# A change to a kernel

A Trainium2 kernel in Tile for eight cores. Each change is traced through the code before it is run; then its result is given, and at the end why.

## The inputs

From the reference program:

~~~python
kernel_name = 'mk_flamingo_gated_d1_seqx_r2_960585'
~~~

The reference program's inputs, by name, type and shape, before any split over the cores:

~~~text
x: bfloat16 [8, 512, 1024]
ctx_2048: bfloat16 [8, 512, 1024]
g_xattn: bfloat16 [1]
g_ffn: bfloat16 [1]
L0_xattn_ssm_kernel: bfloat16 [64, 1024]
L0_xattn_D: bfloat16 [64]
L0_ffn_G: bfloat16 [1024, 8]
L0_ffn_gate_w: bfloat16 [8, 128, 1024]
L0_ffn_up_w: bfloat16 [8, 128, 1024]
L0_ffn_down_w: bfloat16 [8, 1024, 128]
L0_ffn_lora_A: bfloat16 [8, 16, 1024]
L0_ffn_lora_B: bfloat16 [8, 1024, 16]
~~~

## The kernel

This version passes the check below.

~~~python
from concourse import bass, mybir
import concourse.tile as tile
from concourse.libnrt import (
    PhysicalAddress,
    TRN2_NUM_CORES_PER_NODE,
    get_dma_mask_from_physical,
    logical_to_physical_core_id,
)
BF = mybir.dt.bfloat16
F32 = mybir.dt.float32
ALU = mybir.AluOpType
ACTF = mybir.ActivationFunctionType
NB = 8
L = 1024
NK = 8
HC = 8
E = 8
GROUP = [list(range(8))]
def input_shard_spec():
    shard = ("core_a", "core_b", "hbm")
    return {
        "x": (None, shard, None),
        "ctx_2048": (None, shard, None),
        "L0_xattn_ssm_kernel": (shard, None),
        "L0_xattn_D": (shard,),
    }
def V(t, off, *dims):
    b = t[:]
    return bass.AP(b.tensor, b.offset + off, [b.ap[0], *[list(d) for d in dims]])
def D_(t, off, *dims):
    b = t[tuple(slice(None) for _ in t.shape)]
    return bass.AP(b.tensor, b.offset + off, [list(d) for d in dims])
NARM = 4 * TRN2_NUM_CORES_PER_NODE
def chip(arm):
    first = arm.logical - arm.logical % 8
    return [logical_to_physical_core_id(first + r, arm.node_id_4 & 1, trn_type="TRN2") for r in range(8)]
def to_root(arm):
    root = chip(arm)[0]
    me = arm.pa.phys
    return arm.logical % 8, root, get_dma_mask_from_physical(me, root)
def kernel(tc: tile.TileContext, ins: dict, outs: list) -> None:
    nc = tc.nc
    x, ctx = ins["x"], ins["ctx_2048"]
    ssm, Dv = ins["L0_xattn_ssm_kernel"], ins["L0_xattn_D"]
    out = outs[0]
    pid = nc.sync.partition_id()
    order = [2, 3, 4, 5, 6, 7, 0, 1]
    from contextlib import ExitStack
    with ExitStack() as st:
        const = st.enter_context(tc.sbuf_pool(name="const", bufs=1))
        xin = st.enter_context(tc.sbuf_pool(name="xin", bufs=1))
        tp_ = st.enter_context(tc.sbuf_pool(name="toep", bufs=1))
        rows = st.enter_context(tc.sbuf_pool(name="rows", bufs=2))
        scr = st.enter_context(tc.sbuf_pool(name="scr", bufs=3))
        kvp = st.enter_context(tc.sbuf_pool(name="kvp", bufs=2))
        small = st.enter_context(tc.sbuf_pool(name="small", bufs=3))
        ffn = st.enter_context(tc.sbuf_pool(name="ffn", bufs=2))
        x1p = st.enter_context(tc.sbuf_pool(name="x1p", bufs=3))
        rec = st.enter_context(tc.sbuf_pool(name="rec", bufs=1))
        ps_y = st.enter_context(tc.psum_pool(name="ps_y", bufs=2))
        ps_m = st.enter_context(tc.psum_pool(name="ps_m", bufs=2))
        ps_f = st.enter_context(tc.psum_pool(name="ps_f", bufs=4))
        ident = const.tile([128, 128], BF, name="ident")
        nc.gpsimd.memset(ident[:], 1.0)
        nc.gpsimd.affine_select(out=ident[:], in_=ident[:], pattern=[[-1, 128]], base=0,
                                channel_multiplier=1, compare_op=ALU.is_equal, fill=0.0)
        flip = const.tile([128, 128], BF, name="flip")
        nc.gpsimd.memset(flip[:], 1.0)
        nc.gpsimd.affine_select(out=flip[:], in_=flip[:], pattern=[[1, 128]], base=-127,
                                channel_multiplier=1, compare_op=ALU.is_equal, fill=0.0)
        ones = const.tile([128, 128], BF, name="ones")
        nc.gpsimd.memset(ones[:], 1.0 / L)
        cst = const.tile([128, 2], F32, name="cst")
        nhalf, euler = cst[:, 0:1], V(cst, 1, [0, E])
        nc.gpsimd.memset(nhalf, -0.5)
        nc.gpsimd.memset(cst[:, 1:2], 2.718281828459045)
        pieces = [(0, 0, L), (1, 0, L), (2, 0, 512), (2, 512, 512)] + [(3, c, 256) for c in range(0, L, 256)]
        in_sbuf = (2, 3)
        halved = [(3, 0), (3, 768)]
        nsem = len(pieces) + len(halved)
        lands = {}
        for i, (t, c0, w) in enumerate(pieces):
            if t in in_sbuf:
                land = rec.tile([128, 8, w], BF, name=f"land{i}")
                lands[t, c0] = i, land, land[:, 1:8, :]
            else:
                land = nc.dram_tensor(f"land{i}", [8, 8, 16, w], BF)
                lands[t, c0] = i, land, land[:, :, :, :]
        xt, ct, tt, S = {}, {}, {}, {}
        def spd(dma):
            if "sp" in S:
                tc.add_manual_dep(dma.ins, S["sp"].name, mybir.DependencyInfo(
                    mybir.DependencyClass.NoSync, mybir.DependencyReason.DATA), reason="load order")
            S["sp"] = dma.ins
        def load_rows(t, which="cx"):
            a, b = order[2 * t], order[2 * t + 1]
            for (src, d, nm) in ((ctx, ct, "ct"), (x, xt, "xt")):
                if nm[0] not in which:
                    continue
                tl = xin.tile([128, L], BF, name=f"{nm}{t}")
                if b == a + 1:
                    spd(nc.sync.dma_start(out=tl[:], in_=src[:, 8 * a:8 * a + 16, :].rearrange("b s l -> s b l")))
                else:
                    spd(nc.sync.dma_start(out=tl[0:64, :], in_=src[:, 8 * a:8 * a + 8, :].rearrange("b s l -> s b l")))
                    spd(nc.sync.dma_start(out=tl[64:128, :], in_=src[:, 8 * b:8 * b + 8, :].rearrange("b s l -> s b l")))
                d[t] = tl
        def load_toep(h):
            T = tp_.tile([128, L], BF, name=f"T{h}")
            if h == order[0]:
                nc.scalar.dma_start(out=T[:], in_=D_(ssm, h * L - 127, [1, 128], [1, L]))
            elif h == order[1]:
                spd(nc.sync.dma_start(out=T[:], in_=D_(ssm, h * L - 127, [1, 128], [1, L])))
            else:
                spd(nc.sync.dma_start(out=T[:], in_=D_(hpad, h * (L + 128) + 1, [1, 128], [1, L])))
            tt[h] = T
        hpad = nc.dram_tensor("hpad", [HC, 128 + L], BF)
        def pad_kernels():
            z = scr.tile([128, L], BF, name="scr")
            zero = const.tile([HC, 128], BF, name="zero")
            d8 = const.tile([HC, 1], BF, name="d8")
            nc.gpsimd.memset(zero[:], 0.0)
            nc.gpsimd.dma_start(out=z[0:HC, :], in_=ssm[:, :])
            nc.gpsimd.dma_start(out=d8[:], in_=D_(Dv, 0, [1, HC], [1, 1]))
            S["z"] = z, zero, d8
        def store_pad():
            z, zero, d8 = S["z"]
            nc.gpsimd.tensor_tensor(z[0:HC, 0:1], z[0:HC, 0:1], d8[:], ALU.add)
            nc.gpsimd.dma_start(out=hpad[:, 0:128], in_=zero[:])
            nc.gpsimd.dma_start(out=hpad[:, 128:], in_=z[0:HC, :])
        def fix_toep(h):
            T = tt[h]
            nc.gpsimd.affine_select(out=T[:, 0:128], in_=T[:, 0:128], pattern=[[1, 128]], base=-127,
                                    channel_multiplier=1, compare_op=ALU.is_ge, fill=0.0)
            return nc.vector.scalar_tensor_tensor(out=T[:, 0:128], in0=flip[:], scalar=Dbc[:, h:h + 1],
                                                  in1=T[:, 0:128], op0=ALU.mult, op1=ALU.add)
        gv = const.tile([128, 2], BF, name="gv")
        Dbc = const.tile([128, HC], BF, name="Dbc")
        tg = const.tile([128, 2], F32, name="tg")
        load_toep(order[0])
        nc.scalar.activation(tg[:, 0:1], nhalf, ACTF.Silu)
        def load_consts():
            pad_kernels()
            spd(nc.sync.dma_start(out=gv[:, 0:1], in_=D_(ins["g_xattn"], 0, [0, 128], [1, 1])))
            spd(nc.sync.dma_start(out=gv[:, 1:2], in_=D_(ins["g_ffn"], 0, [0, 128], [1, 1])))
        Wg = const.tile([128, NK, E * 128], BF, name="Wg")
        Wu = const.tile([128, NK, E * 128], BF, name="Wu")
        Wx = const.tile([128, NK, 144], BF, name="Wx")
        Wd = const.tile([128, E + 1, L], BF, name="Wd")
        lbn, lbT = (V(lands[3, 768][1], L * j, [128, 8], [1, 128]) for j in range(2))
        gw = ins["L0_ffn_gate_w"][:, :, :].rearrange("e f h -> (e f) h")
        uw = ins["L0_ffn_up_w"][:, :, :].rearrange("e f h -> (e f) h")
        la = ins["L0_ffn_lora_A"][:, :, :].rearrange("e r h -> (e r) h")
        def load_wx():
            spd(nc.sync.dma_start(out=Wx[:, :, 128:136], in_=ins["L0_ffn_G"][:, :].rearrange("(k p) e -> p k e", p=128)))
            spd(nc.sync.dma_start_transpose(out=Wx[:, :, 0:128], in_=la))
        def load_w(W, w, hf):
            spd(nc.sync.dma_start_transpose(out=W[:, :, hf * 512:hf * 512 + 512], in_=w[hf * 512:hf * 512 + 512, :]))
        def load_wd(hf):
            dw = ins["L0_ffn_down_w"][4 * hf:4 * hf + 4, :, :].rearrange("e h f -> (e h) f")
            b = Wd[:, 4 * hf:4 * hf + 4, :].rearrange("p e h -> p (e h)").unsqueeze(1)
            spd(nc.sync.dma_start_transpose(out=b, in_=dw))
        def load_lora_b():
            spd(nc.sync.dma_start(out=lbn, in_=ins["L0_ffn_lora_B"][:, :, :].rearrange("e (p q) r -> p e (q r)", p=128)))
        def prep_lora_b():
            lb2 = scr.tile([128, 8, 128], BF, name="scr")
            land = lands[3, 768][1]
            nc.gpsimd.tensor_copy(V(lb2, 0, [16, 8], [128, 8], [1, 16]), V(land, 0, [128, 8], [16, 8], [1, 16]))
            spd(nc.sync.dma_start_transpose(out=lbT, in_=lb2[:].rearrange("p q r -> p (q r)")))
        def place_lora_b():
            nc.scalar.copy(V(Wd, E * L, [8, 128], [1, 8]), V(lands[3, 768][1], L, [1, 128], [128, 8]))
        def load_xT(t):
            xT = xin.tile([128, NK, 128], BF, name=f"xT{t}")
            spd(nc.sync.dma_start_transpose(out=xT[:], in_=xt[t][:]))
            S["xT", t] = xT
        def wrap_k(t, h, eng, b0=0, b1=NK):
            kT = S["k", t]
            eng.tensor_copy(kT[:, h, b0:b1, 64:96], kT[:, h, b0:b1, 0:32])
        def k_rev(t):
            cr = S["cr", t] = scr.tile([128, L], BF, name="scr")
            nc.gpsimd.tensor_copy(V(cr, 0, [128, NK], [1, 128]), V(ct[t], 127, [128, NK], [-1, 128]))
        def k_rev0(h, b0, b1):
            if "cr0" not in S:
                S["cr0"] = scr.tile([128, L], BF, name="scr")
            o, i = (t[64 * h:64 * h + 64, :] for t in (S["cr0"], ct[0]))
            (nc.scalar.copy if h else nc.vector.tensor_copy)(
                bass.AP(o.tensor, o.offset + b0 * 128, [o.ap[0], [128, b1 - b0], [1, 128]]),
                bass.AP(i.tensor, i.offset + b0 * 128 + 127, [i.ap[0], [128, b1 - b0], [-1, 128]]))
        def k_T0(h, *cuts):
            if h == 0:
                S["k", 0] = rows.tile([128, 2, NK, 96], BF, name="kT")
            kT = S["k", 0]
            r = slice(64 * h, 64 * h + 64)
            ps = ps_m.tile([128, NK, 64], BF, name="m")
            for b0, b1 in cuts:
                for k in range(b0, b1):
                    nc.tensor.transpose(ps[:, k, :], S["cr0"][r, k * 128:(k + 1) * 128], ident[r, r])
                nc.scalar.copy(kT[:, h, b0:b1, 0:64], ps[:, b0:b1, :])
                if b1 < NK:
                    warm_pe(2)
        def k_T(t):
            kT = S["k", t] = rows.tile([128, 2, NK, 96], BF, name="kT")
            cr = S["cr", t]
            if t < 2:
                ps = ps_m.tile([128, NK, 128], BF, name="m")
                for k in range(NK):
                    nc.tensor.transpose(ps[:, k, :], cr[:, k * 128:(k + 1) * 128], ident[:])
                for h in range(2):
                    nc.scalar.copy(kT[:, h, :, 0:64], ps[:, :, h * 64:h * 64 + 64])
            else:
                for h in range(2):
                    spd(nc.sync.dma_start_transpose(out=kT[:, h, :, 0:64], in_=cr[h * 64:h * 64 + 64, :]))
        def k_wrap(t):
            for h in range(2):
                wrap_k(t, h, nc.gpsimd)
        def q_stats(t):
            xs = xt[t]
            stt = small.tile([128, 2, 6], F32, name="bst")
            mv = small.tile([128, 2], F32, name="mv")
            rs = small.tile([128, 1], F32, name="rs")
            for c in range(2):
                nc.vector.bn_stats(stt[:, c, :], xs[:, c * 512:(c + 1) * 512])
            nc.vector.bn_aggr(mv[:], stt[:])
            nc.gpsimd.tensor_scalar(rs[:], mv[:, 1:2], 1e-5, None, ALU.add)
            nc.gpsimd.tensor_tensor(rs[:], rs[:], nhalf, ALU.pow)
            nc.gpsimd.tensor_tensor(rs[:], rs[:], tg[:, 0:1], ALU.mult)
            S["st", t] = mv, rs
        def q_norm(t):
            mv, rs = S["st", t]
            qn = scr.tile([128, L], BF, name="scr")
            nc.vector.tensor_scalar(qn[:], xt[t][:], mv[:, 0:1], rs[:], ALU.subtract, ALU.mult)
            S["qn", t] = qn
        def q_T(t):
            qn = S["qn", t]
            qe = rows.tile([128, 2, NK, 128], BF, name="qe")
            if t < 2:
                ps2 = ps_m.tile([128, NK, 128], BF, name="m")
                for k in range(NK):
                    nc.tensor.transpose(ps2[:, k, :], qn[:, k * 128:(k + 1) * 128], ident[:])
            for h in range(2):
                if t < 2:
                    nc.scalar.copy(qe[:, h, :, 32:96], ps2[:, :, h * 64:h * 64 + 64])
                else:
                    spd(nc.sync.dma_start_transpose(out=qe[:, h, :, 32:96], in_=qn[h * 64:h * 64 + 64, :]))
            x1T = x1p.tile([128, NK, 128], BF, name="x1T")
            S["row", t] = qe, x1T
        def q_wrap(t):
            qe = S["row", t][0]
            for h in range(2):
                nc.gpsimd.tensor_copy(qe[:, h, :, 8:32], qe[:, h, :, 72:96])
                S["wrap", t] = nc.gpsimd.tensor_copy(qe[:, h, :, 96:128], qe[:, h, :, 32:64]).ins
        def kvm(i, b0=0, b1=NK):
            t, hh = divmod(i, 2)
            kT = S["k", t]
            if b0 == 0:
                S["kv", i] = kvp.tile([128, NK, 288], BF, name="kv")
            kv = S["kv", i]
            ko = hh * NK * 96 + b0 * 96
            n = b1 - b0
            nc.vector.tensor_tensor(V(kv, b0 * 288, [288, n], [64, 4], [1, 64]),
                                    V(kT, ko, [96, n], [0, 4], [1, 64]),
                                    V(kT, ko, [96, n], [8, 4], [1, 64]), ALU.mult)
            if b1 == NK:
                ko = hh * NK * 96
                nc.vector.tensor_tensor(V(kv, 256, [288, NK], [1, 32]),
                                        V(kT, ko, [96, NK], [1, 32]),
                                        V(kT, ko + 32, [96, NK], [1, 32]), ALU.mult)
        def conv(i, mid={}):
            T = tt[order[i]]
            kv = S["kv", i]
            ye = kvp.tile([128, NK, 4, 88], BF, name="ye")
            y4 = kvp.tile([128, NK, 32], BF, name="y4")
            for p in range(4):
                yb = ps_y.tile([128, 2, 256], F32, name="y")
                for d in range(2 * p + 2):
                    lhsT = T[:, d * 128:(d + 1) * 128]
                    if d <= 2 * p:
                        nc.tensor.matmul(yb[:], lhsT, kv[:, 2 * p - d:2 * p - d + 2, 0:256],
                                         start=d == 0, stop=False)
                    else:
                        nc.tensor.matmul(yb[:, 1, :], lhsT, kv[:, 0, 0:256], start=False, stop=True)
                nc.scalar.copy(V(ye, 2 * p * 352 + 24, [352, 2], [88, 4], [1, 64]),
                               V(yb, 0, [256, 2], [64, 4], [1, 64]))
                nc.scalar.copy(V(ye, 2 * p * 352 + 88, [352, 2], [88, 3], [1, 24]),
                               V(yb, 64 + 40, [256, 2], [64, 3], [1, 24]))
                if p in mid:
                    mid[p]()
            b4 = ps_m.tile([128, NK, 32], F32, name="m")
            for d in range(NK):
                nc.tensor.matmul(b4[:, d:NK, :], T[:, d * 128:(d + 1) * 128], kv[:, 0:NK - d, 256:288],
                                 start=d == 0, stop=d == NK - 1)
            nc.scalar.copy(y4[:], b4[:])
            S["y", i] = ye, y4
        def prod_y4(i, eng):
            t, hh = divmod(i, 2)
            qe = S["row", t][0]
            ye, y4 = S["y", i]
            Z = S["w", i] = kvp.tile([128, NK, 8, 64], BF, name="Z")
            eng.tensor_tensor(V(Z, 256, [512, NK], [32, 2], [1, 32]),
                              V(y4, 0, [32, NK], [0, 2], [1, 32]),
                              V(qe, hh * NK * 128 + 64, [128, NK], [32, 2], [1, 32]), ALU.mult)
        def prod_mul(i):
            t, hh = divmod(i, 2)
            qe = S["row", t][0]
            ye, y4 = S["y", i]
            qo = hh * NK * 128
            if ("w", i) not in S:
                prod_y4(i, nc.vector)
            Z = S["w", i]
            nc.vector.tensor_tensor(V(Z, 0, [512, NK], [64, 4], [1, 64]),
                                    V(ye, 24, [352, NK], [88, 4], [1, 64]),
                                    V(qe, qo + 32, [128, NK], [8, 4], [1, 64]), ALU.mult)
            nc.vector.tensor_tensor(V(Z, 320, [512, NK], [64, 3], [1, 64]),
                                    V(ye, 88 + 16, [352, NK], [80, 3], [1, 64]),
                                    V(qe, qo + 24, [128, NK], [-8, 3], [1, 64]), ALU.mult)
        def prod_sum(i):
            prod_sum1(i)
            prod_sum2(i)
        def prod_sum1(i):
            Z = S["w", i]
            nc.vector.tensor_tensor(V(Z, 0, [512, NK], [1, 256]), V(Z, 0, [512, NK], [1, 256]),
                                    V(Z, 256, [512, NK], [1, 256]), ALU.add)
        def prod_sum2(i):
            Z = S["w", i]
            nc.vector.tensor_tensor(V(Z, 256, [512, NK], [1, 128]), V(Z, 0, [512, NK], [1, 128]),
                                    V(Z, 128, [512, NK], [1, 128]), ALU.add)
            nc.vector.tensor_tensor(Z[:, :, 6, :], Z[:, :, 4, :], Z[:, :, 5, :], ALU.add)
            t, hh = divmod(i, 2)
            x1T = S["row", t][1]
            nc.vector.tensor_tensor(x1T[:, :, hh * 64:hh * 64 + 64], S["xT", t][:, :, hh * 64:hh * 64 + 64],
                                    S["w", i][:, :, 6, :], ALU.add)
        def prod(i):
            prod_mul(i)
            prod_sum(i)
        def ffn_pre(t):
            x1T = S["row", t][1]
            pre = S["pre", t] = scr.tile([128, L], BF, name="scr")
            nc.gpsimd.tensor_tensor(pre[:, 0:512], V(x1T, 0, [1, 512]), V(x1T, 512, [1, 512]), ALU.add)
            nc.gpsimd.tensor_tensor(pre[:, 512:768], pre[:, 0:256], pre[:, 256:512], ALU.add)
            nc.gpsimd.tensor_tensor(pre[:, 768:896], pre[:, 512:640], pre[:, 640:768], ALU.add)
        def ffn_mean(t):
            x1T = S["row", t][1]
            mean = ps_m.tile([128, 128], F32, name="m")
            nc.tensor.matmul(mean[:], ones[:], S["pre", t][:, 768:896], start=True, stop=True)
            xc = ffn.tile([128, NK, 128], BF, name="xc")
            nc.vector.tensor_tensor(xc[:], x1T[:], V(mean, 0, [0, NK], [1, 128]), ALU.subtract)
            S["xc", t] = xc
        def ffn_sq(t):
            sq = scr.tile([128, NK, 128], BF, name="scr")
            nc.scalar.activation(sq[:], S["xc", t][:], ACTF.Square)
            S["sq", t] = sq
        def ffn_ms(t):
            xc, sq = S["xc", t], S["sq", t]
            ms = ps_m.tile([128, 137], F32, name="m")
            for k in range(NK):
                nc.tensor.matmul(ms[:, 136:137], sq[:, k, :], ones[:, 0:1], start=k == 0, stop=k == NK - 1)
            for k in range(NK):
                nc.tensor.matmul(ms[:, 0:136], xc[:, k, :], Wx[:, k, 0:136], start=k == 0, stop=k == NK - 1)
            rstd = small.tile([128, 1], F32, name="rstd")
            nc.vector.tensor_scalar(rstd[:], ms[:, 136:137], 1e-5, None, ALU.add)
            nc.gpsimd.tensor_tensor(rstd[:], rstd[:], nhalf, ALU.pow)
            S["rstd", t] = ms, rstd
        def ffn_exp(t):
            ms, rstd = S["rstd", t]
            lg = small.tile([128, E], F32, name="lg")
            nc.vector.tensor_scalar(lg[:], ms[:, 128:136], rstd[:], None, ALU.mult)
            m8 = small.tile([128, 8], F32, name="m8")
            nc.vector.max(m8[:], lg[:])
            nc.vector.tensor_scalar(lg[:], lg[:], m8[:, 0:1], None, ALU.subtract)
            ex = small.tile([128, E], F32, name="ex")
            nc.gpsimd.tensor_tensor(ex[:], euler, lg[:], ALU.pow)
            S["ms", t] = ms, rstd, m8, ex
        def ffn_wr(t):
            ms, rstd, m8, ex = S["ms", t]
            sm = small.tile([128, 1], F32, name="sm")
            nc.vector.reduce_sum(sm[:], ex[:], axis=mybir.AxisListType.X)
            nc.vector.max(m8[:], ex[:])
            nc.vector.memset(m8[:, 2:8], -1.0)
            wr = small.tile([128, E], F32, name="wr")
            nc.vector.match_replace(wr[:], m8[:], ex[:], 0.0)
            nc.vector.tensor_tensor(wr[:], ex[:], wr[:], ALU.subtract)
            nc.vector.reciprocal(sm[:], sm[:])
            nc.vector.tensor_scalar(sm[:], sm[:], rstd[:], tg[:, 1:2], ALU.mult, ALU.mult)
            nc.vector.tensor_scalar(wr[:], wr[:], sm[:], None, ALU.mult)
            S["ffn", t] = S["row", t][1], S["xc", t], ms, rstd, wr
        def slot(e):
            return 4 if e == E else e + (e > 3)
        def ffn_gu(t, e0, n, between=None, now=True):
            x1T, xc, ms, rstd, wr = S["ffn", t]
            if e0 == 0:
                gd = ffn.tile([128, (E + 1) * 128], BF, name="gd")
                gT = ffn.tile([128, E + 1, 128], BF, name="gT")
                S["g", t] = x1T, gd, gT
            x1T, gd, gT = S["g", t]
            w = n * 128
            g = ps_f.tile([128, w], F32, name="f")
            u = ps_f.tile([128, w], F32, name="f")
            for k in range(NK):
                nc.tensor.matmul(g[:], xc[:, k, :], Wg[:, k, e0 * 128:e0 * 128 + w],
                                 start=k == 0, stop=k == NK - 1)
            if between:
                between()
            for k in range(NK):
                nc.tensor.matmul(u[:], xc[:, k, :], Wu[:, k, e0 * 128:e0 * 128 + w],
                                 start=k == 0, stop=k == NK - 1)
            S["gu", t, e0] = g, u
            if now:
                ffn_gd(t, e0, n)
        def ffn_gd(t, e0, n):
            x1T, xc, ms, rstd, wr = S["ffn", t]
            x1T, gd, gT = S["g", t]
            g, u = S["gu", t, e0]
            w = n * 128
            if e0 == 0:
                nc.vector.tensor_tensor(V(gd, slot(E) * 128, [16, 8], [1, 16]), V(ms, 0, [16, 8], [1, 16]),
                                        V(wr, 0, [1, 8], [0, 16]), ALU.mult)
            sg = ffn.tile([128, w], BF, name="sg")
            nc.scalar.activation(sg[:], g[:], ACTF.Silu, scale=rstd[:])
            for e in range(n):
                nc.vector.tensor_scalar(sg[:, e * 128:(e + 1) * 128], sg[:, e * 128:(e + 1) * 128],
                                        wr[:, e0 + e:e0 + e + 1], None, ALU.mult)
            nc.vector.tensor_tensor(gd[:, slot(e0) * 128:slot(e0) * 128 + w], u[:], sg[:], ALU.mult)
        def ffn_tp(t, es):
            x1T, gd, gT = S["g", t]
            s0, n = slot(es[0]), len(es)
            if t == 0:
                spd(nc.sync.dma_start_transpose(out=gT[:, s0:s0 + n, :], in_=gd[:, s0 * 128:(s0 + n) * 128]))
                return
            gp = (ps_m if t == 3 else ps_f).tile([128, 5, 128], BF, name="m" if t == 3 else "f")
            for j in range(n):
                nc.tensor.transpose(gp[:, j, :], gd[:, (s0 + j) * 128:(s0 + j + 1) * 128], ident[:])
            nc.scalar.copy(gT[:, s0:s0 + n, :], gp[:, 0:n, :])
        def ffn_o(t, c0, w, es=(0, 1, 2, 3, E, 4, 5, 6, 7), o=None):
            x1T, gd, gT = S["g", t]
            if o is None:
                o = ps_f.tile([128, w], F32, name="f")
                for k in range(w // 128 if t == 3 else 0):
                    nc.tensor.matmul(o[:, k * 128:(k + 1) * 128], x1T[:, c0 // 128 + k, :], ident[:],
                                     start=k == 0, stop=False)
            for e in es:
                nc.tensor.matmul(o[:], gT[:, slot(e), :], Wd[:, e, c0:c0 + w],
                                 start=e == 0 and t < 3, stop=e == 7)
            return o
        def x1_rows(t):
            x1T = S["row", t][1]
            spd(nc.sync.dma_start_transpose(out=xt[t][:].rearrange("p (k l) -> p k l", k=NK),
                                            in_=x1T[:].rearrange("p k s -> p (k s)")))
        def ffn_out(t, c0, w, o, eng):
            dst = lands[t, c0][1][:, 0, :] if t in in_sbuf else ct[t][:, c0:c0 + w]
            if eng == nc.gpsimd:
                nc.scalar.copy(dst, o[:])
                eng.tensor_tensor(dst, dst, xt[t][:, c0:c0 + w], ALU.add)
            elif eng == nc.scalar:
                eng.copy(dst, o[:])
            elif t == 3:
                eng.tensor_copy(dst, o[:])
            else:
                eng.tensor_tensor(dst, o[:], xt[t][:, c0:c0 + w], ALU.add)
            if t in in_sbuf:
                send(t, dst, c0, w)
        def send(t, ob, c0, w):
            slot, land, dest = lands[t, c0]
            parts = [(slot, 0, 128)]
            if (t, c0) in halved:
                parts = [(slot, 0, 64), (len(pieces) + halved.index((t, c0)), 64, 128)]
            if "cc" not in S:
                S["cc"] = st.enter_context(tc.collective(
                    replica_groups=GROUP, shared_outs=[d for _, _, d in lands.values()], sems=nsem + 1))
                for sig in S["cc"].barrier_signals:
                    tc.add_manual_dep(sig, S["gate"].name, mybir.DependencyInfo(
                        mybir.DependencyClass.NoSync, mybir.DependencyReason.DATA), reason="after the last transpose")
            cc = S["cc"]
            own = 1 if t in in_sbuf else 0
            for arm in tc.SwitchCoreId([mybir.EngineType.Pool], n=NARM):
                me, root, mask = to_root(arm)
                pa = PhysicalAddress.from_phys(root)
                for sem, p0, p1 in parts if me >= own else ():
                    to = land[p0:p1, me, :] if t in in_sbuf else land[:, me, :, :].rearrange("b s l -> s b l")
                    cc.remote_dma(to, ob[p0:p1, :], remote_sem=cc.sems[sem], pid=pa.pnc, routing_id=pa.rid,
                                  dma_engine_mask=mask, local_sem=cc.sems[nsem] if t == 3 else None)
                if t == 3 and c0 + w == L and me >= own:
                    mine = [lands[k][1][:, 0, :] for k in lands if k[0] == 3]
                    sent = len(mine) + sum(k[0] == 3 for k in halved)
                    cc.wait_inc(cc.sems[nsem], sent * bin(mask).count("1"),
                                acquire_for_writing=mine, block_collective=True)
                if me == 0:
                    total = sum(bin(get_dma_mask_from_physical(q, root)).count("1") for q in chip(arm)[own:])
                    for sem, p0, p1 in parts:
                        cc.wait_inc(cc.sems[sem], total, acquire=[land[p0:p1, 1:8, :] if t in in_sbuf else dest])
            s0 = order[2 * t] * 8
            if t in in_sbuf:
                for _, p0, p1 in parts:
                    nc.sync.dma_start(out=D_(out, (s0 + p0 // 8) * L + c0, [L, (p1 - p0) // 8], [64 * L, 64], [1, w]),
                                      in_=land[p0:p1, :, :], cond=pid == 0)
            else:
                for q in range(2):
                    nc.sync.dma_start(
                        out=out[4 * q:4 * q + 4, :, c0:c0 + w].rearrange("b (r s) l -> (b r) s l", r=8)[:, s0:s0 + 16, :],
                        in_=land[4 * q:4 * q + 4, :, :, :].rearrange("b r s l -> (b r) s l"), cond=pid == 0)
        ct[0] = xin.tile([128, L], BF, name="ct0")
        for j in range(2):
            h = order[j]
            spd(nc.sync.dma_start(out=ct[0][64 * j:64 * j + 64, :], in_=ctx[:, 8 * h:8 * h + 8, :].rearrange("b s l -> s b l")))
        spd(nc.sync.dma_start(out=Dbc[:], in_=D_(Dv, 0, [0, 128], [1, HC])))
        load_rows(0, "x")
        load_toep(order[1])
        load_consts()
        load_rows(1)
        wsrc = Wd[:, E, 0:256]
        nc.vector.memset(wsrc, 1.0)
        def warm_pe(n):
            sink = ps_f.tile([128, 512], F32, name="f")
            for _ in range(n):
                nc.tensor.matmul(sink[:, 0:256], wsrc[:, 0:128], wsrc, start=True, stop=True)
        PE, DVE, POOL, ACT = (mybir.EngineType.PE, mybir.EngineType.DVE, mybir.EngineType.Pool,
                              mybir.EngineType.Activation)
        early, late = (0, 1, 2, 3, E), (4, 5, 6, 7)
        with tc.manual_schedule(engines={PE, DVE, POOL, ACT}):
            warm_pe(11)
            k_rev0(0, 0, 2)
            k_rev0(0, 2, NK)
            k_T0(0, (0, 2), (2, NK))
            wrap_k(0, 0, nc.vector, 0, 2)
            fix_toep(order[0])
            kvm(0, 0, 2)
            wrap_k(0, 0, nc.vector, 2, NK)
            kvm(0, 2, 4)
            kvm(0, 4, NK)
            k_rev0(1, 0, NK)
            warm_pe(3)
            nc.scalar.activation(tg[:], gv[:], ACTF.Tanh)
            fix_toep(order[1])
            store_pad()
            load_xT(0)
            load_rows(2)
            load_wx()
            load_toep(order[2])
            load_toep(order[3])
            k_rev(1)
            conv(0, {1: lambda: k_T0(1, (0, NK)), 2: lambda: k_T(1)})
            q_stats(0)
            wrap_k(0, 1, nc.vector)
            kvm(1)
            q_norm(0)
            k_wrap(1)
            q_stats(1)
            kvm(2)
            load_lora_b()
            load_w(Wg, gw, 0)
            load_xT(1)
            q_norm(1)
            conv(1, {0: lambda: q_T(0), 2: lambda: q_T(1)})
            q_wrap(0)
            prod_y4(0, nc.gpsimd)
            prod(0)
            q_wrap(1)
            k_rev(2)
            prod_y4(1, nc.gpsimd)
            load_w(Wu, uw, 0)
            k_T(2)
            k_wrap(2)
            kvm(3)
            conv(2)
            load_toep(order[4])
            load_toep(order[5])
            load_rows(3)
            prod(1)
            kvm(4)
            load_w(Wg, gw, 1)
            prep_lora_b()
            ffn_pre(0)
            conv(3)
            prod_y4(2, nc.gpsimd)
            prod_mul(2)
            load_xT(2)
            load_w(Wu, uw, 1)
            conv(4, {0: lambda: ffn_mean(0), 2: lambda: ffn_sq(0)})
            prod_sum(2)
            k_rev(3)
            prod_y4(3, nc.gpsimd)
            q_stats(2)
            kvm(5)
            ffn_ms(0)
            q_norm(2)
            q_T(2)
            ffn_exp(0)
            place_lora_b()
            load_wd(0)
            prod_mul(3)
            q_wrap(2)
            ffn_wr(0)
            ffn_gu(0, 0, 4)
            ffn_tp(0, early)
            load_wd(1)
            prod_sum(3)
            ffn_pre(1)
            ffn_gu(0, 4, 4)
            ffn_tp(0, late)
            conv(5)
            prod(4)
            k_T(3)
            k_wrap(3)
            load_toep(order[6])
            load_toep(order[7])
            load_xT(3)
            x1_rows(0)
            x1_rows(1)
            ffn_mean(1)
            o0 = ffn_o(0, 0, 512, early)
            ffn_sq(1)
            kvm(6)
            o1 = ffn_o(0, 512, 512, early)
            ffn_o(0, 0, 512, late, o0)
            ffn_o(0, 512, 512, late, o1)
            prod_mul(5)
            ffn_ms(1)
            prod_sum1(5)
            ffn_exp(1)
            q_stats(3)
            prod_sum2(5)
            x1_rows(2)
            ffn_wr(1)
            q_norm(3)
            q_T(3)
            ffn_pre(2)
            ffn_out(0, 0, 512, o0, nc.gpsimd)
            ffn_out(0, 512, 512, o1, nc.gpsimd)
            q_wrap(3)
            S["gate"] = nc.gpsimd.tensor_tensor(S["st", 3][1][:], xt[2][:, 0:1], S["xT", 3][:, 0, 0:1], ALU.add).ins
        with tc.manual_schedule(engines={PE, DVE}):
            send(0, ct[0][:], 0, L)
            ffn_gu(1, 0, 4)
            kvm(7)
            conv(6)
            ffn_gu(1, 4, 4, lambda: (ffn_mean(2), ffn_tp(1, early)), now=False)
            ffn_sq(2)
            prod(6)
            ffn_gd(1, 4, 4)
            conv(7, {1: lambda: ffn_ms(2)})
            ffn_exp(2)
            prod_mul(7)
            ffn_wr(2)
            prod_sum(7)
            ffn_tp(1, late)
            for hf in range(2):
                ffn_out(1, hf * 512, 512, ffn_o(1, hf * 512, 512), nc.gpsimd)
            ffn_pre(3)
            send(1, ct[1][:], 0, L)
            ffn_gu(2, 0, 4)
            ffn_gu(2, 4, 4, lambda: ffn_tp(2, early))
            ffn_mean(3)
            ffn_sq(3)
            o0 = ffn_o(2, 0, 512, early)
            ffn_tp(2, late)
            o1 = ffn_o(2, 512, 512, early)
            ffn_out(2, 0, 512, ffn_o(2, 0, 512, late, o0), nc.vector)
            ffn_ms(3)
            ffn_exp(3)
            ffn_wr(3)
            ffn_out(2, 512, 512, ffn_o(2, 512, 512, late, o1), nc.vector)
            ffn_gu(3, 0, 4)
            ffn_gu(3, 4, 2)
            ffn_tp(3, early)
            ffn_gu(3, 6, 2, lambda: ffn_tp(3, (4, 5)))
            o0 = ffn_o(3, 0, 256, (*early, 4, 5))
            ffn_tp(3, (6, 7))
            o1 = ffn_o(3, 256, 256, (0, 1, 2))
            ffn_out(3, 0, 256, ffn_o(3, 0, 256, (6, 7), o0), nc.scalar)
            ffn_out(3, 256, 256, ffn_o(3, 256, 256, (3, E, 4, 5, 6, 7), o1), nc.vector)
            ffn_out(3, 512, 256, ffn_o(3, 512, 256), nc.scalar)
            ffn_out(3, 768, 256, ffn_o(3, 768, 256), nc.vector)
~~~

## The check

Each version is built for the chip and then run in the instruction-level simulator with its race detector on. The run must end, and the outputs must be finite and agree with the reference within bounds. A version can fail by a data race, a semaphore race, a deadlock, NaN or inf, wrong values, a read of memory that it has not written, or a refusal by the build. The simulator fills memory that was never written with NaN and refuses most reads of bytes that still belong to an earlier tile. Tile gives a tile its slot at its first write; tiles of one tag take their slots in the order in which the code first writes them, while other ready work may be reordered; a deadlock over slots is found when the kernel is built.

## Change 1, to the kernel above

~~~diff
--- before.py
+++ after.py
@@ -54,6 +54,7 @@
         scr = st.enter_context(tc.sbuf_pool(name="scr", bufs=3))
         kvp = st.enter_context(tc.sbuf_pool(name="kvp", bufs=2))
         small = st.enter_context(tc.sbuf_pool(name="small", bufs=3))
+        karp = st.enter_context(tc.sbuf_pool(name="karp", bufs=1))
         ffn = st.enter_context(tc.sbuf_pool(name="ffn", bufs=2))
         x1p = st.enter_context(tc.sbuf_pool(name="x1p", bufs=3))
         rec = st.enter_context(tc.sbuf_pool(name="rec", bufs=1))
@@ -264,32 +265,81 @@
                 nc.vector.tensor_tensor(V(kv, 256, [288, NK], [1, 32]),
                                         V(kT, ko, [96, NK], [1, 32]),
                                         V(kT, ko + 32, [96, NK], [1, 32]), ALU.mult)
+        def kar_T(i):
+            T = tt[order[i]]
+            if i < 7:
+                TS = V(lands[3, 0][1], i % 3 * 640, [128, 5], [1, 128])
+            else:
+                TS = karp.tile([128, 5, 128], BF, name="TS")[:, :, :]
+            S["TS", i] = TS
+            t3 = T[:].rearrange("p (d c) -> p d c", c=128)
+            nc.gpsimd.tensor_tensor(TS, t3[:, 1:6, :], t3[:, 3:8, :], ALU.add)
+        def kar_u(i, eng):
+            kv = S["kv", i]
+            ud = S["ud", i] = karp.tile([128, 2, 256], BF, name="ud")
+            eng.tensor_tensor(ud[:], kv[:, 0:2, 0:256], kv[:, 2:4, 0:256], ALU.subtract)
         def conv(i, mid={}):
             T = tt[order[i]]
             kv = S["kv", i]
             ye = kvp.tile([128, NK, 4, 88], BF, name="ye")
             y4 = kvp.tile([128, NK, 32], BF, name="y4")
-            for p in range(4):
+            S["y", i] = ye, y4
+            kar = ("ud", i) in S
+            def blk(d):
+                return T[:, d * 128:(d + 1) * 128]
+            def main(p):
+                return V(ye, 2 * p * 352 + 24, [352, 2], [88, 4], [1, 64])
+            def tail(p, src):
+                nc.scalar.copy(V(ye, 2 * p * 352 + 88, [352, 2], [88, 3], [1, 24]), src)
+            def by_groups(b):
+                return V(b, 0, [256, 2], [64, 4], [1, 64])
+            def last_four():
+                b4 = ps_m.tile([128, NK, 32], F32, name="m")
+                for d in range(NK):
+                    nc.tensor.matmul(b4[:, d:NK, :], blk(d), kv[:, 0:NK - d, 256:288],
+                                     start=d == 0, stop=d == NK - 1)
+                nc.scalar.copy(y4[:], b4[:])
+            def pair(yb, W, src, j, start=False, stop=False):
+                lo, md, hi = W
+                nc.tensor.matmul(yb[:], md, src[:, j:j + 2, 0:256], start=start, stop=False)
+                if lo is not None:
+                    nc.tensor.matmul(yb[:, 0, :], lo, src[:, j + 1, 0:256], start=False, stop=False)
+                nc.tensor.matmul(yb[:, 1, :], hi, src[:, j, 0:256], start=False, stop=stop)
+            for p in range(2 if kar else 4):
                 yb = ps_y.tile([128, 2, 256], F32, name="y")
                 for d in range(2 * p + 2):
-                    lhsT = T[:, d * 128:(d + 1) * 128]
                     if d <= 2 * p:
-                        nc.tensor.matmul(yb[:], lhsT, kv[:, 2 * p - d:2 * p - d + 2, 0:256],
+                        nc.tensor.matmul(yb[:], blk(d), kv[:, 2 * p - d:2 * p - d + 2, 0:256],
                                          start=d == 0, stop=False)
                     else:
-                        nc.tensor.matmul(yb[:, 1, :], lhsT, kv[:, 0, 0:256], start=False, stop=True)
-                nc.scalar.copy(V(ye, 2 * p * 352 + 24, [352, 2], [88, 4], [1, 64]),
-                               V(yb, 0, [256, 2], [64, 4], [1, 64]))
-                nc.scalar.copy(V(ye, 2 * p * 352 + 88, [352, 2], [88, 3], [1, 24]),
-                               V(yb, 64 + 40, [256, 2], [64, 3], [1, 24]))
+                        nc.tensor.matmul(yb[:, 1, :], blk(d), kv[:, 0, 0:256], start=False, stop=True)
+                nc.scalar.copy(main(p), by_groups(yb))
+                tail(p, V(yb, 64 + 40, [256, 2], [64, 3], [1, 24]))
                 if p in mid:
                     mid[p]()
-            b4 = ps_m.tile([128, NK, 32], F32, name="m")
-            for d in range(NK):
-                nc.tensor.matmul(b4[:, d:NK, :], T[:, d * 128:(d + 1) * 128], kv[:, 0:NK - d, 256:288],
-                                 start=d == 0, stop=d == NK - 1)
-            nc.scalar.copy(y4[:], b4[:])
-            S["y", i] = ye, y4
+            if kar:
+                ud, TS = S["ud", i], S["TS", i]
+                yp = ps_y.tile([128, 2, 256], F32, name="y")
+                pair(yp, [blk(3), blk(4), blk(5)], ud, 0, start=True, stop=True)
+                P = karp.tile([128, 2, 256], BF, name="P")
+                nc.scalar.copy(P[:], yp[:])
+                last_four()
+                y2 = ps_y.tile([128, 2, 256], F32, name="y")
+                pair(y2, [None, blk(0), blk(1)], kv, 4, start=True)
+                pair(y2, [TS[:, j, :] for j in (0, 1, 2)], kv, 2, stop=True)
+                if 2 in mid:
+                    mid[2]()
+                y3 = ps_y.tile([128, 2, 256], F32, name="y")
+                pair(y3, [None, blk(0), blk(1)], kv, 6, start=True)
+                pair(y3, [blk(1), blk(2), blk(3)], kv, 4)
+                pair(y3, [TS[:, j, :] for j in (2, 3, 4)], kv, 0, stop=True)
+                def evict():
+                    for p, yb, op in ((2, y2, ALU.add), (3, y3, ALU.subtract)):
+                        nc.vector.tensor_tensor(main(p), by_groups(yb), by_groups(P), op)
+                        tail(p, V(ye, 2 * p * 352 + 24 + 88 + 40, [352, 2], [88, 3], [1, 24]))
+                S["evict", i] = evict
+            else:
+                last_four()
         def prod_y4(i, eng):
             t, hh = divmod(i, 2)
             qe = S["row", t][0]
@@ -303,6 +353,8 @@
             qe = S["row", t][0]
             ye, y4 = S["y", i]
             qo = hh * NK * 128
+            if ("evict", i) in S:
+                S["evict", i]()
             if ("w", i) not in S:
                 prod_y4(i, nc.vector)
             Z = S["w", i]
@@ -577,6 +629,7 @@
             prod_sum(2)
             k_rev(3)
             prod_y4(3, nc.gpsimd)
+            kar_T(5)
             q_stats(2)
             kvm(5)
             ffn_ms(0)
@@ -587,6 +640,8 @@
             load_wd(0)
             prod_mul(3)
             q_wrap(2)
+            prod_y4(4, nc.gpsimd)
+            kar_u(5, nc.gpsimd)
             ffn_wr(0)
             ffn_gu(0, 0, 4)
             ffn_tp(0, early)
@@ -608,9 +663,12 @@
             o0 = ffn_o(0, 0, 512, early)
             ffn_sq(1)
             kvm(6)
+            kar_u(6, nc.gpsimd)
+            kar_T(6)
             o1 = ffn_o(0, 512, 512, early)
             ffn_o(0, 0, 512, late, o0)
             ffn_o(0, 512, 512, late, o1)
+            prod_y4(5, nc.gpsimd)
             prod_mul(5)
             ffn_ms(1)
             prod_sum1(5)
@@ -622,6 +680,7 @@
             q_norm(3)
             q_T(3)
             ffn_pre(2)
+            kar_T(7)
             ffn_out(0, 0, 512, o0, nc.gpsimd)
             ffn_out(0, 512, 512, o1, nc.gpsimd)
             q_wrap(3)
@@ -630,6 +689,7 @@
             send(0, ct[0][:], 0, L)
             ffn_gu(1, 0, 4)
             kvm(7)
+            kar_u(7, nc.vector)
             conv(6)
             ffn_gu(1, 4, 4, lambda: (ffn_mean(2), ffn_tp(1, early)), now=False)
             ffn_sq(2)
~~~

### Trace

1. Hunks in order.
 - Pool `karp`, bufs=1: tags `TS`, `ud`, `P`.
 - `kar_T`: Pool sums Toeplitz blocks into part of `lands[3, 0]` (i=5, 6) or a `karp` tile (i=7). `kar_u`: difference of kv blocks.
 - `conv`: three-product form when `ud` exists, five `y` tiles over two ps_y slots, `P`, deferred `evict`.
 - `prod_mul`: calls `evict`.
 - Schedule: `kar_T(5)`, `prod_y4(4)`, `kar_u(5)`, `kar_u(6)`, `kar_T(6)`, `prod_y4(5)`, `kar_T(7)`, and `kar_u(7, nc.vector)` just before `conv(6)`.

2. Space, in bytes per partition with small tiles rounded to 32. const 54688; xin 24576; toep 16384; rows 14336; scr 6144; kvp 37888; small 960; ffn 15360; x1p 6144; rec 8192·2 + 4096·4 = 32768. Sum 209248. karp adds 1280 + 1024 + 1024 = 3328, giving 212576. The Trainium skill gives about 208 KiB usable, 212992. It fits by a few hundred bytes on the printed tiles.

3. Algebra. `pair` gives yb0 = md·s_j + lo·s_{j+1} and yb1 = md·s_{j+1} + hi·s_j. TS_j = T_{j+1} + T_{j+3}, and ud_j = k_j − k_{j+2}.
 - P0 = T4k0 − T4k2 + T3k1 − T3k3. P1 = T4k1 − T4k3 + T5k0 − T5k2.
 - y2 first half: T0k4 + (T2+T4)k2 + (T1+T3)k3. Adding P0 gives T0k4+T1k3+T2k2+T3k1+T4k0, which is block 4.
 - y2 second half: T0k5 + T1k4 + (T2+T4)k3 + (T3+T5)k2 + P1 is block 5.
 - y3 first half: T0k6 + T2k4 + T1k5 + (T4+T6)k0 + (T3+T5)k1 − P0 leaves T6k0+T5k1+T4k2+T3k3+T2k4+T1k5+T0k6, block 6.
 - y3 second half: T0k7+T1k6+T2k5+T3k4+(T4+T6)k1+(T5+T7)k0 − P1 is block 7.
 The values are right; only bf16 roundings of `ud`, `TS` and `P` are added.

4. Tail copy. The old source was yb at 64+40, group 1. The new source is ye at `24 + 88 + 40`, step 88: group 1's main area, element 40. The destination is unchanged. `evict` writes main on VectorE, then ScalarE copies the tail, then `prod_mul` reads both. All pass through one tile, so Tile orders them. Closed.

5. Operand legality. `evict` has one PSUM input (`yb`) and one SBUF input (`P`), with three free dims each. `kar_T` and `kar_u` on Pool touch SBUF only. Each accumulation in a `y` tile opens with `start=True` over the whole [2, 256] fp32 bank, 2 KiB, and nothing else opens a group in that bank before it is finished. Closed.

6. ps_y slots, A and B. In a changed conv: p=0 takes A, p=1 B, `yp` A, `y2` B, `y3` A. The first three are emptied by ScalarE. `y2` and `y3` stay until `prod_mul`. conv(6) needs `prod_mul(5)`, earlier on VectorE. conv(7) needs `prod(6)`, whose VectorE predecessors need only TensorE work before conv(7). No cycle.

7. Does `kar_u(7, nc.vector)` before `conv(6)` deadlock on `ud`, bufs=1? ud7's first write waits for ud6's last read, the `yp` matmuls of conv(6). TensorE reaches them after `ffn_gu(1, 0, 4)`, whose VectorE part, `ffn_gd(1, 0, 4)`, precedes `kar_u(7)`. Blocks p=0 and p=1 are emptied by ScalarE. conv(6) needs nothing from VectorE behind `kar_u(7)`; VectorE stalls, then goes on. `P` with bufs=1: P6 waits for `prod_mul(5)`, and P7 for `prod(6)`; both are ahead. Closed.

8. Early `prod_y4`. For i=4, it follows conv(4) and `q_wrap(2)`, so qe columns 64 to 127 are written. Z4 takes Z2's slot, done at `prod_sum(2)`. For i=5, it follows conv(5); Z5 takes Z3's slot, done at `prod_sum(3)`. Closed.

9. `kar_T` sources. T5 is loaded before conv(3), T6 and T7 after conv(5), each before its `kar_T`. Blocks 1 to 7 are read, untouched by `fix_toep`. In the land tile of 2048 elements, i=5 takes 1280 to 1919 and i=6 takes 0 to 639. In bounds and written before read.

10. Who else owns `lands[3, 0]`? Its share is `land[:, 1:8, :]`, elements 256 to 2047, listed in `shared_outs=[d for _, _, d in lands.values()]`. Peers write row `me` there: `to = land[p0:p1, me, :]`, for `me >= 1`. TS of conv(6) covers rows 0 and 1 wholly and half of row 2. Its blocks TS2 and TS3 lie in row 1, and TS4 in row 2.

11. When does the root let peers write? The collective is entered in the first `send`, `send(0, ct[0][:], 0, L)`, and its `barrier_signals` get an edge from `S["gate"]`. conv(5) was traced before that, so earlier accesses can be ordered before the signals. conv(6) stands three calls after `send(0)`, and there it reads `TS[:, j, :]` with j = 2, 3, 4 out of rows 1 and 2. The signal does not wait for a later read: the gate is a Pool instruction that depends on `st`, `xt[2]` and `xT`, not on conv(6).

12. Could something else hold back core 1's write to row 1? Its (3, 0) DMA follows its own conv(6) and conv(7), but that is core 1's TensorE. Its wait on the root is the barrier. The root sends no later printed message to it. Engines and cores run independently; the Trainium skill says unsynchronised access to the same memory is a real hazard. The lora scratch in `lands[3, 768]` differs: `place_lora_b` reads it before `send(0)`. TS7 sits in `karp`, so conv(7) is free of this.

13. In time, the root's conv(6) would normally finish long before a peer's last piece, so the values would probably be right. The missing order is what remains. How the collective treats reads traced after its signals is not printed; that is the main uncertainty.

14. Weighing: the algebra, slots, PSUM groups and space close. The one fault is conv(6) reading TensorE weights from rows 1 and 2 of `lands[3, 0]` after the root has released those rows to cores 1 and 2. The forecast is a data race between the root's matmul reads and remote DMA writes; a build refusal or a pass is the lesser possibility.

Verdict before the run: it fails with a data race (chance of passing: 36 in 100).

### Result

The version failed with a data race.

~~~text
concourse.bass_interp.WorkerRaceCondition: Worker process crashed during simulation: 1 (exit code 1)
Worker 1 raised bass_rust.RaceCondition: Multi-core race on land4_151: prior op issued by core 0, current op issued by core 2 (detected on core 0)
WRITE(land4_151) without proper synchronization with prior op READ(land4_151) which is core 0 PE instruction #711, but this WRITE is only synchronized with core 0 PE instructions through #630.
Prior Instruction I-7817 :  PE Ldweights in=[dt.bfloat16@land4_151_set+512:[[2048, 128], [1, 128]]] tile_size=(128, 128) tile_position=(0, 0)  layer=timed_kernel
Current Instruction I-3638 :  PL RemoteDMAHostgenTriggerAnt wait:S[monotonic_255]>=R[Pool_monotonic_255_cnt] out=[dt.bfloat16@land4_151_set+512:[[2048, 64], [1, 256]]] in=[dt.bfloat16@land4_151_set:[[2048, 64], [1, 256]]] local_sem_update=SyncUpdate(sync_type='semaphore', id=111, ant_name='collective_10_88', update_mode='sem-add-imm', update_value=16, update_reg=None) dma_engine_masks=[65535] alu_ops=[0] n_srcs=[1] n_dsts=[1] dst_core_ids=[4] dst_routing_ids=[0] dst_write_sems=[105] dst_write_sem_names=['collective_4_88'] src_core_ids=[256] src_read_sems=[256] src_read_sem_names=['']  layer=ti [cut]
Prior Instruction Traceback:
File "kernel.py", line 693, in kernel
conv(6)
File "kernel.py", line 335, in conv
pair(y3, [TS[:, j, :] for j in (2, 3, 4)], kv, 0, stop=True)
File "kernel.py", line 307, in pair
nc.tensor.matmul(yb[:, 1, :], hi, src[:, j, 0:256], start=False, stop=stop)
Current Instruction Traceback:
File "kernel.py", line 727, in kernel
ffn_out(3, 0, 256, ffn_o(3, 0, 256, (6, 7), o0), nc.scalar)
~~~

## Trying a fix

Step 11 found this: `land4_151` is `lands[3, 0]`, +512 is row 2 (TS4 in `y3`), core 0 PE #711 reads it, and core 2's write is ordered only after #630. TS6 needs unshared memory; the `karp` slot costs no space if `kar_T(7)` follows `conv(6)`.

~~~diff
--- before.py
+++ after.py
@@ -268,5 +268,5 @@
         def kar_T(i):
             T = tt[order[i]]
-            if i < 7:
+            if i < 6:
                 TS = V(lands[3, 0][1], i % 3 * 640, [128, 5], [1, 128])
             else:
@@ -681,5 +681,4 @@
             q_T(3)
             ffn_pre(2)
-            kar_T(7)
             ffn_out(0, 0, 512, o0, nc.gpsimd)
             ffn_out(0, 512, 512, o1, nc.gpsimd)
@@ -692,4 +691,5 @@
             kar_u(7, nc.vector)
             conv(6)
+            kar_T(7)
             ffn_gu(1, 4, 4, lambda: (ffn_mean(2), ffn_tp(1, early)), now=False)
             ffn_sq(2)
~~~

After the patch only TS5, of the TS buffers, uses the shared landing rows, and `conv(5)` reads it before the collective is entered, so the signals can wait for it. The space total stays at 212576 bytes. The new risk is the single `TS` slot: `kar_T(7)` waits on Pool for `conv(6)`, which needs nothing behind it there. A second race hidden by the first, or a refusal over the slot, remains possible. Chance of passing: 83 in 100.

The patched version passed the check.

The run confirms that the patched version builds, ends and passes the check; it was not run on a chip. The patch cures the fault: TS6 leaves the shared rows. It gives up the early `kar_T(7)`, which now waits for `conv(6)` to free the one `TS` slot. Row 0 of `lands[2, 0]` (four blocks) and of `lands[3, 0]` (the fifth) would be another place, outside every peer's rows; it was not tried. No hunk was tested alone.

## Why change 1 failed

The code and the message decide this: with no other order between root and peer, scratch in a row that a peer writes must be read before the signal that releases it, because the signals order the peers only behind accesses traced earlier.

The kernel before the change made no such late read; its scratch in `lands[3, 768]` is read before `send(0)`.

On a chip nothing orders the two either, as far as the printed code and message show: core 2 writes only after its own last row's FFN, which makes wrong values unlikely but is no order.

The trace in hindsight. The forecast was right, and by the real cause. Steps 10 and 11 decided it.

Step 11 miscounts: "conv(6) stands three calls after `send(0)`". Three calls stand between (`ffn_gu(1, 0, 4)`, `kvm(7)`, `kar_u(7, nc.vector)`), so it is the fourth.

The sums in step 2 (209248, 3328, 212576) recount correctly, as does the algebra of step 3.

The result settles step 13's doubt: the signals do not cover reads traced after them. Row 1 against core 1 is the same fault, likely but not named by the message; the patched version has neither. That the values would have come out right was not run.

To carry over. When scratch is parked in a tile that peers write remotely, compare the scratch's element range with each peer's row. Where they overlap, check that its last local read is traced before the collective's signals go out, or that something else orders the peer's write after that read.
